# A change to a kernel

A Trainium2 kernel in Tile for eight cores. Each change is traced through the code before it is run; then its result is given, and at the end why.

## The inputs

From the reference program:

~~~python
kernel_name = 'mk_conv_preact_d2_conv_nchw512_d53f94'
~~~

The reference program's inputs, by name, type and shape, before any split over the cores:

~~~text
x: bfloat16 [2, 512, 64, 64]
L0_conv_ln_w: bfloat16 [512]
L0_conv_ln_b: bfloat16 [512]
L0_conv_in_proj_w: bfloat16 [2048, 512]
L0_conv_conv_w: bfloat16 [1024, 4]
L0_conv_conv_b: bfloat16 [1024]
L0_conv_x_proj_w: bfloat16 [64, 1024]
L0_conv_dt_proj_w: bfloat16 [1024, 32]
L0_conv_dt_proj_b: bfloat16 [1024]
L0_conv_A_log: bfloat16 [1024, 16]
L0_conv_D_skip: bfloat16 [1024]
L0_conv_out_proj_w: bfloat16 [512, 1024]
L1_conv_w_qkv: bfloat16 [1536, 512]
L1_conv_w_out: bfloat16 [512, 512]
L1_conv_b_out: bfloat16 [512]
~~~

## The kernel

This version passes the check below. Parts that the changes do not touch are left out, as marked.

~~~python
import concourse.bass as bass
import concourse.tile as tile
from contextlib import ExitStack
from concourse import mybir
from concourse.kernels.custom_comms.mesh import (
    tile_mesh_allgather_device,
    tile_mesh_alltoall_device,
)
BF = mybir.dt.bfloat16
F32 = mybir.dt.float32
H16 = mybir.dt.float16
ALU = mybir.AluOpType
AF = mybir.ActivationFunctionType
AX = mybir.AxisListType
RG = [list(range(8))]
L = 4096
T = 512
NCH = L // T
N = 16
NP = N // 2
CH = [(0, 1), (1, 2), (3, 2), (5, 2), (7, 1)]
def input_shard_spec():
    return {}
def kernel(tc, ins, outs):
    nc = tc.nc
    PE, V, S, G, SP = nc.tensor, nc.vector, nc.scalar, nc.gpsimd, nc.sync
    with tc.manual_schedule(engines={mybir.EngineType.Activation}):
        body(tc, nc, PE, V, S, G, SP, ins, outs)
def body(tc, nc, PE, V, S, G, SP, ins, outs):
# ... lines 30 to 36 left out
    def P0(n):
        return ins["L0_conv_" + n]
    def P1(n):
        return ins["L1_conv_" + n]
    with ExitStack() as top:
        cst = top.enter_context(tc.sbuf_pool(name="cst", bufs=1))
        misc = top.enter_context(tc.psum_pool(name="misc", bufs=2))
        dram = top.enter_context(tc.tile_pool(name="dram", bufs=2, space=bass.MemoryType.DRAM))
        alt = {"pool": None, "i": 0}
        def mps(shape, dt=F32):
            if alt["pool"] is not None:
                alt["i"] += 1
                if alt["i"] % 2:
                    return alt["pool"].tile(shape, dt, tag=alt["tag"], name="m")
            return misc.tile(shape, dt, tag="m", name="m")
        def ctile(shape, dt, name):
            return cst.tile(shape, dt, name=name)
        def rsqrt_eps(dst, src, tmp, eps):
            S.activation(tmp, src, AF.Ln, bias=eps)
            S.activation(dst, tmp, AF.Exp, scale=-0.5)
        def lnexp():
            S.preload_act_table_set("natural_log_exp_and_others")
        lnexp()
        late = {}
        bo = ctile([128, 4], F32, "bo")
        eps5 = ctile([128, 1], F32, "eps5")
# ... lines 63 to 69 stand in the diff
        pro = pro_st.enter_context(tc.sbuf_pool(name="pro", bufs=1, side="right"))
        with ExitStack() as ph1:
            big = ph1.enter_context(tc.sbuf_pool(name="big", bufs=1))
            ck = ph1.enter_context(tc.sbuf_pool(name="ck", bufs=2))
            wk = ph1.enter_context(tc.sbuf_pool(name="wk", bufs=3))
            psb = ph1.enter_context(tc.psum_pool(name="psb", bufs=2))
            psy = ph1.enter_context(tc.psum_pool(name="psy", bufs=1))
            ddr = ph1.enter_context(tc.tile_pool(name="ddr", bufs=1, space=bass.MemoryType.DRAM))
            alt["pool"] = psb
            alt["tag"] = "bp"
            def bt(shape, dt, name):
                return big.tile(shape, dt, name=name)
            xst = [ck.tile([128, 4, T], BF, name="xst", tag="xq", bufs=3) for _ in range(2)]
            xsv = x[bass.ds(bidx, 1), :, bass.ds((pid % 4) * 16, 16), :].rearrange("b (g p) h w -> p (b g) (h w)", p=128)
            for i in range(2):
                for hf in range(2):
                    SP.dma_start(out=xst[i][:, 2 * hf:2 * hf + 2, :], in_=xsv[:, 2 * hf:2 * hf + 2, i * T:(i + 1) * T])
            xv = x[bass.ds(bidx, 1), :, :, :].rearrange("b (g p) h w -> p (b g) (h w)", p=128)
            state = {p: {} for p in range(NCH)}
            st_c = {c: {} for c in range(len(CH))}
            def load(p):
# ... lines 91 to 97 stand in the diff
                         in_=P0("in_proj_w")[bass.ds(d0 + 1024, 256), :].rearrange("(k p) c -> p k c", p=128))
            load(0)
            V.memset(eps5[:], 1e-5)
            V.memset(ident[:], 1.0)
            G.affine_select(out=ident[:], in_=ident[:], pattern=[[-1, 128]], compare_op=ALU.is_equal,
                            fill=0.0, base=0, channel_multiplier=1)
            V.tensor_copy(identh[:], ident[:])
            V.memset(gm[:], 1.0 / 16.0)
            G.affine_select(out=gm[:], in_=gm[:], pattern=[[-16, 8], [0, 16]], compare_op=ALU.is_ge,
# ... lines 107 to 119 stand in the diff
                f = bt(shape, F32, name)
                V.tensor_copy(f[:], t[:])
                return t, f
            lnw_b, lnw = loadvec(P0("ln_w")[:].rearrange("(g p) -> p g", p=128), [128, 4], "lnw")
# ... lines 124 to 132 stand in the diff
                             in_=P0("dt_proj_w")[bass.ds(d0, 256), :].rearrange("(k p) r -> p k r", p=128))
            _, dtb = loadvec(P0("dt_proj_b")[bass.ds(d0, 256)].rearrange("(k p) -> p k", p=128), [128, 2], "dtb")
            _, alog = loadvec(P0("A_log")[bass.ds(d0, 256), :].rearrange("(k p) n -> p k n", p=128), [128, 2, N], "alog")
            _, dsk = loadvec(P0("D_skip")[bass.ds(d0, 256)].rearrange("(k p) -> p k", p=128), [128, 2], "dsk")
            bob = bt([128, 4], BF, "bob")
            SP.dma_start(out=bob[:], in_=P1("b_out")[:].rearrange("(g p) -> p g", p=128))
            V.tensor_copy(bo[:], bob[:])
            load(1)
            zt = ck.tile([128, 2, 8, 128], H16, name="zt", tag="dg", bufs=8)
            V.memset(zt[:], 0.0)
            dgd = []
            for j in range(NP):
                d_ = ddr.tile([128 * 2049], H16, name=f"dgd{j}")
# ... lines 146 to 153 stand in the diff
                    V.bn_stats(bst1[:, cb, i, :], xst[i][:, cb, :])
                V.bn_aggr(mv1[:, cb, :], bst1[:, cb, :, :])
            s3h = bt([128, 2, 2], F32, "s3h")
            for i in range(2):
                S.activation(junk[:], xst[i][:, 3, :], AF.Copy, accum_out=s3h[:, 0, i:i + 1])
                S.activation(junk[:], xst[i][:, 3, :], AF.Square, accum_out=s3h[:, 1, i:i + 1])
            s3 = bt([128, 2], F32, "s3")
            V.tensor_add(s3[:], s3h[:, :, 0], s3h[:, :, 1])
            sq1 = bt([128, 3], F32, "sq1")
            V.tensor_mul(sq1[:], mv1[:, :, 0], mv1[:, :, 0])
# ... lines 164 to 170 stand in the diff
                for i, s_ in enumerate(src_list):
                    PE.transpose(ps[0:s_.shape[1], i * 128:i * 128 + s_.shape[0]], s_, ident[0:s_.shape[0], 0:s_.shape[0]])
                for dst, sl in dst_list:
                    if eng == "v":
                        V.tensor_copy(dst, ps[sl])
                    else:
                        S.activation(dst, ps[sl], AF.Copy)
            wT = pro.tile([128, 4, 512], BF, name="wT")
            for cb in range(4):
                transpose_to([(wT[:, cb, :], (slice(None), slice(0, 512)))],
                             [wsrc[:, o, cb * 128:(cb + 1) * 128] for o in range(4)], "v" if cb % 2 else "s")
            wxpT = bt([128, 2, 64], H16, "wxpT")
            for k in range(2):
                transpose_to([(wxpT[:, k, :], (slice(None), slice(0, 64)))], [wxp[:, k * 128:(k + 1) * 128]], "v")
# ... lines 185 to 194 stand in the diff
                for j in range(4):
                    V.tensor_scalar(cdg[:, k, j, :], ident[:], cw[:, k, j:j + 1], None, ALU.mult)
                V.tensor_scalar(ddg[:, k, :], ident[:], dsk[:, k:k + 1], None, ALU.mult)
            selB = bt([128, N], H16, "selB")
            V.tensor_add(selB[:], ident[:, 32:48], ident[:, 96:112])
            selC = bt([128, N], H16, "selC")
            V.tensor_add(selC[:], ident[:, 48:64], ident[:, 112:128])
            hlast = bt([128, 2, N], BF, "hlast")
            V.memset(hlast[:], 0.0)
            def square(p, eng):
                xq = ck.tile([128, 4, T], BF, name="xq", tag="xq", bufs=3)
                xc = state[p]["xc"]
                if eng == "v":
                    V.tensor_mul(xq[:], xc[:], xc[:])
                else:
                    S.activation(xq[:], xc[:], AF.Square)
                state[p]["xq"] = xq
# ... lines 212 to 245 left out
            c3 = bt([128, 4], F32, "c3")
            def wscale():
# ... lines 248 to 255 left out
                V.tensor_scalar(c12[:], c12p[:], isb[0:2, :], None, ALU.mult)
                c3p = mps([128, 4])
                for o in range(4):
                    for cb in range(4):
                        PE.matmul(c3p[:, o:o + 1], wT[:, cb, o * 128:(o + 1) * 128], lnb_b[:, cb:cb + 1],
                                  start=cb == 0, stop=cb == 3)
                V.tensor_copy(c3[:], c3p[:])
            def ln_a(p):
                xc, xq = state[p]["xc"], state[p]["xq"]
                ps = mps([128, 4, 3])
                for tb in range(4):
                    for cb in range(4):
# ... lines 268 to 273 stand in the diff
                V.tensor_scalar(mu, ps[:, :, 0], O12[:, 0:1], None, ALU.add)
                V.scalar_tensor_tensor(nv, mu, -1.0, mu, ALU.mult, ALU.mult)
                V.scalar_tensor_tensor(nv, e2, O12[:, 1:2], nv, ALU.add, ALU.add)
                V.tensor_scalar(nv, nv, 0.0, None, ALU.max)
                state[p]["ts"] = ts
            def ln_b(p):
                ts = state[p]["ts"]
# ... lines 281 to 290 stand in the diff
            def ln_c(p):
# ... lines 292 to 307 stand in the diff
                for cb in range(4):
                    PE.matmul(q[:], wTs[:, cb, o * 128:(o + 1) * 128], s_["xr"][:, cb, :], start=cb == 0, stop=False)
                PE.matmul(q[:], c12[:, o * 128:(o + 1) * 128], s_["rw"][:], start=False, stop=True)
                return q
            def cstart(c):
# ... lines 313 to 340 stand in the diff
                    t_ = st_c[c]["xs"]
                    S.activation(t_[:, k, 0:W], t_[:, k, 0:W], AF.Silu)
            def silu_z(c):
                W = CH[c][1] * T
# ... lines 345 to 396 stand in the diff
                    d_ = st_c[c]["delta"][k]
                    S.activation(d_[:, 0:W], d_[:, 0:W], AF.Softplus)
                lnexp()
# ... lines 400 to 418 stand in the diff
                W = np_ * T
                tb = 4 * np_
                dg = ck.tile([128, 2, 8, 128], H16, name="dg", bufs=8)
                if direct:
                    for i in range(2):
                        n = 2 * j + i
                        G.affine_select(out=dg[:, i, 0:tb, :], in_=s_["bT"][:, 0:tb, n:n + 1].to_broadcast([128, tb, 128]),
                                        pattern=[[0, tb], [1, 128]], compare_op=ALU.is_equal, fill=0.0, base=0,
                                        channel_multiplier=-1)
                else:
                    dv = dgd[j][:].rearrange("(p f) -> p f", f=2049)[:, 0:2048].rearrange("p (i t f) -> p i t f", i=2, f=128)[:, :, 0:tb, 0]
                    for i in range(2):
                        SP.dma_start(out=dv[:, i, :], in_=s_["bT"][:, 0:tb, 2 * j + i])
                cbc = ck.tile([128, 2, 2 * T], BF, name="cbc", bufs=8)
                SP.dma_start(out=cbc[:, :, 0:W], in_=s_["cd"][2 * j:2 * j + 2, 0:W].partition_broadcast(128))
                if not direct:
                    rv = dgd[j][0:128 * 2048].rearrange("(p i t f) -> p i t f", i=2, f=128, t=8)
# ... lines 436 to 486 stand in the diff
                for g_ in range(4):
                    for b in range(2):
                        SP.dma_start(out=xo[:, g_, b, 0:np_, :],
# ... lines 490 to 611 stand in the diff
            alt["pool"] = ps2
            alt["tag"] = "m2"
            def wt(shape, dt, name):
                return w2.tile(shape, dt, name=name)
            wqkvT = wt([128, 4, 1536], H16, "wqkvT")
            wo2T = wt([128, 4, 512], BF, "wo2T")
            for j in range(4):
                ws = w2.tile([128, 4, 512], BF, name="ws", bufs=2)
                w_ = P1("w_qkv")[j * 512:(j + 1) * 512, :] if j < 3 else P1("w_out")[:, :]
                SP.dma_start(out=ws[:], in_=w_.rearrange("(o p) c -> p o c", p=128))
# ... lines 622 to 682 left out
            V.tensor_scalar(nm[:], nm[:], -1.0, None, ALU.mult)
            ek = wt([128, 8, T], H16, "ek")
            ctl = wt([128, 8, 66], F32, "ctl")
            ssum = wt([128, 8], F32, "ssum")
            for i in range(8):
                S.activation(ek[:, i, :], kf[:, i, :], AF.Exp, bias=nm[:, i:i + 1], accum_out=ssum[:, i:i + 1])
            ekT = wt([128, 2, 4, 512], H16, "ekT")
            for b in range(2):
                for tb in range(4):
                    pt = mps([128, 4, 128], H16)
                    for o in range(4):
# ... lines 694 to 699 stand in the diff
                    for tb in range(4):
                        PE.matmul(p[:], vT[:, b, tb, o * 128:(o + 1) * 128], ekT[:, b, tb, o * 128:(o + 1) * 128], start=tb == 0, stop=tb == 3)
                    V.tensor_mul(cx[:, o * 2 + b, :], p[:], hmask[:])
            ssa = wt([128, 8, 8], F32, "ssa")
            tile_mesh_allgather_device(tc, ssa[:], ssum[:], "R p f -> S p R f", replica_groups=RG)
            cxa = wt([128, 8, 1024], BF, "cxa")
            tile_mesh_allgather_device(tc, cxa[:], cx[:].rearrange("p a b -> p (a b)"), "R p f -> S p R f", replica_groups=RG)
            rs = wt([128, 8], F32, "rs")
            V.tensor_reduce(out=rs[:], in_=ssa[:].rearrange("p r f -> p f r"), axis=AX.X, op=ALU.add)
            V.reciprocal(rs[:], rs[:])
            cxs = wt([128, 1024], BF, "cxs")
# ... lines 711 to 736 left out
~~~

## The check

Each version is built for the chip and then run in the instruction-level simulator with its race detector on. The run must end, and the outputs must be finite and agree with the reference within bounds. A version can fail by a data race, a semaphore race, a deadlock, NaN or inf, wrong values, a read of memory that it has not written, or a refusal by the build. The simulator fills memory that was never written with NaN and refuses most reads of bytes that still belong to an earlier tile. Tile gives a tile its slot at its first write; tiles of one tag take their slots in the order in which the code first writes them, while other ready work may be reordered; a deadlock over slots is found when the kernel is built.

## Change 1, to the kernel above

~~~diff
--- before.py
+++ after.py
@@ -63,7 +63,6 @@
         ident = ctile([128, 128], BF, "ident")
         identh = ctile([128, 128], H16, "identh")
         gm = ctile([128, 128], F32, "gm")
-        hmask = ctile([128, 128], F32, "hmask")
         lp = top.enter_context(tc.sbuf_pool(name="late", bufs=1, side="right"))
         x2 = lp.tile([128, 4, 2, T], BF, name="x2")
         pro_st = ExitStack()
@@ -91,7 +90,7 @@
                 xc = ck.tile([128, 4, T], BF, name="xc")
                 SP.dma_start(out=xc[:], in_=xv[:, :, p * T:(p + 1) * T])
                 state[p]["xc"] = xc
-            wsrc = pro.tile([128, 4, 512], BF, name="wsrc")
+            wsrc = ck.tile([128, 4, 512], BF, name="wsrc", tag="xq", bufs=3)
             SP.dma_start(out=wsrc[:, 0:2, :],
                          in_=P0("in_proj_w")[bass.ds(d0, 256), :].rearrange("(k p) c -> p k c", p=128))
             SP.dma_start(out=wsrc[:, 2:4, :],
@@ -107,13 +106,10 @@
                             fill=0.0, base=0, channel_multiplier=1)
             G.affine_select(out=gm[:], in_=gm[:], pattern=[[16, 8], [0, 16]], compare_op=ALU.is_ge,
                             fill=0.0, base=15, channel_multiplier=-1)
-            o512 = bt([128, 128], F32, "o512")
+            o512 = pro.tile([128, 128], F32, name="o512")
             V.memset(o512[:], 1.0 / 512.0)
             onesh = bt([128, 128], H16, "onesh")
             V.memset(onesh[:], 1.0)
-            V.memset(hmask[:], 0.0)
-            V.memset(hmask[0:64, 0:64], 1.0)
-            V.memset(hmask[64:128, 64:128], 1.0)
             def loadvec(src, shape, name):
                 t = bt(shape, BF, name + "_b")
                 SP.dma_start(out=t[:], in_=src)
@@ -124,9 +120,9 @@
             lnb_b, lnb = loadvec(P0("ln_b")[:].rearrange("(g p) -> p g", p=128), [128, 4], "lnb")
             _, cw = loadvec(P0("conv_w")[bass.ds(d0, 256), :].rearrange("(k p) n -> p k n", p=128), [128, 2, 4], "cw")
             _, cb_ = loadvec(P0("conv_b")[bass.ds(d0, 256)].rearrange("(k p) -> p k", p=128), [128, 2], "cbias")
-            wxp = bt([64, 256], BF, "wxp")
+            wxp = pro.tile([64, 256], BF, name="wxp")
             SP.dma_start(out=wxp[:], in_=P0("x_proj_w")[:, bass.ds(d0, 256)])
-            wdt = bt([128, 2, 128], BF, "wdt")
+            wdt = pro.tile([128, 2, 128], BF, name="wdt")
             V.memset(wdt[:], 0.0)
             for q in range(2):
                 SP.dma_start(out=wdt[:, :, q * 64:q * 64 + 32],
@@ -146,8 +142,8 @@
                 SP.dma_start(out=d_[0:128 * 2048].rearrange("(p f) -> p f", f=2048), in_=zt[:].rearrange("p a b c -> p (a b c)"))
                 dgd.append(d_)
             stq = bt([128, 2, 4], F32, "stq")
-            bst1 = bt([128, 3, 2, 6], F32, "bst1")
-            mv1 = bt([128, 3, 2], F32, "mv1")
+            bst1 = pro.tile([128, 3, 2, 6], F32, name="bst1")
+            mv1 = pro.tile([128, 3, 2], F32, name="mv1")
             junk = psb.tile([128, T], F32, name="junk", tag="bp")
             for cb in range(3):
                 for i in range(2):
@@ -164,7 +160,7 @@
             V.tensor_copy(stq[:, 0, 0:3], mv1[:, :, 0])
             V.tensor_add(stq[:, 1, 0:3], mv1[:, :, 1], sq1[:])
             V.tensor_scalar(stq[:, :, 3], s3[:], 1.0 / 1024, None, ALU.mult)
-            sta1 = bt([128, 8, 8], F32, "sta1")
+            sta1 = pro.tile([128, 8, 8], F32, name="sta1")
             tile_mesh_allgather_device(tc, sta1[:], stq[:].rearrange("p a b -> p (a b)"), "R p f -> S p R f", replica_groups=RG)
             def transpose_to(dst_list, src_list, eng):
                 ps = mps([128, 128 * len(src_list)], BF)
@@ -185,10 +181,9 @@
             wdtT = bt([128, 2, 128], H16, "wdtT")
             for k in range(2):
                 transpose_to([(wdtT[:, k, :], (slice(None), slice(0, 128)))], [wdt[:, k, :]], "v")
-            aexp = bt([128, 2, N], F32, "aexp")
-            S.activation(aexp[:], alog[:], AF.Exp)
-            A = bt([128, 2, N], F32, "A")
-            V.tensor_scalar(A[:], aexp[:], -1.0, None, ALU.mult)
+            A = alog
+            S.activation(A[:], alog[:], AF.Exp)
+            V.tensor_scalar(A[:], A[:], -1.0, None, ALU.mult)
             cdg = bt([128, 2, 4, 128], H16, "cdg")
             ddg = bt([128, 2, 128], H16, "ddg")
             for k in range(2):
@@ -268,6 +263,9 @@
                         PE.matmul(ps[:, tb, 0:2], xc[:, cb, tb * 128:(tb + 1) * 128], scc[:, cb, 0:2], start=cb == 0, stop=cb == 3)
                     for cb in range(4):
                         PE.matmul(ps[:, tb, 2:3], xq[:, cb, tb * 128:(tb + 1) * 128], scc[:, cb, 2:3], start=cb == 0, stop=cb == 3)
+                state[p]["lps"] = ps
+            def ln_d(p):
+                ps = state[p]["lps"]
                 ts = wk.tile([128, 4, 4], F32, name="ts", bufs=2)
                 mu, e2, nv = ts[:, 0, :], ts[:, 1, :], ts[:, 2, :]
                 V.tensor_reduce(out=e2, in_=ps[:, :, 1:3], axis=AX.X, op=ALU.add)
@@ -281,10 +279,13 @@
                 mu, nv, r = ts[:, 0, :], ts[:, 2, :], ts[:, 3, :]
                 S.activation(nv, nv, AF.Ln, bias=eps5[:])
                 S.activation(r, nv, AF.Exp, scale=-0.5, bias=lsb[:])
+            def ln_e(p):
+                ts = state[p]["ts"]
+                mu, r = ts[:, 0, :], ts[:, 3, :]
                 rr2 = wk.tile([128, 4, 2], H16, name="rr2", bufs=2)
                 V.tensor_mul(rr2[:, :, 0], mu, r)
                 V.tensor_copy(rr2[:, :, 1], r)
-                dgr = wk.tile([128, 4, 128], H16, name="dgr", bufs=1)
+                dgr = wk.tile([128, 4, 128], H16, name="dgr", bufs=2)
                 for tb in range(4):
                     V.tensor_scalar(dgr[:, tb, :], identh[:], r[:, tb:tb + 1], None, ALU.mult)
                 state[p].update(rr2=rr2, dgr=dgr)
@@ -292,16 +293,20 @@
                 rr2, dgr = state[p]["rr2"], state[p]["dgr"]
                 rp = mps([128, T])
                 PE.matmul(rp[:], onesh[:], dgr[:].rearrange("p a b -> p (a b)"), start=True, stop=True)
-                rb = ck.tile([128, T], H16, name="rb", bufs=2)
-                S.activation(rb[:], rp[:], AF.Copy)
                 rwp = mps([2, T])
                 for tb in range(4):
                     PE.matmul(rwp[:, tb * 128:(tb + 1) * 128], rr2[:, tb, :], identh[:], start=True, stop=True)
-                rw = ck.tile([2, T], H16, name="rw", bufs=2)
-                S.activation(rw[:], rwp[:], AF.Copy)
+                def e():
+                    rb = ck.tile([128, T], H16, name="rb", bufs=2)
+                    S.activation(rb[:], rp[:], AF.Copy)
+                    rw = ck.tile([2, T], H16, name="rw", bufs=2)
+                    S.activation(rw[:], rwp[:], AF.Copy)
+                    state[p].update(rb=rb, rw=rw)
+                return e
+            def mkxr(p):
                 xr = ck.tile([128, 4, T], H16, name="xr", tag="xq", bufs=3)
-                V.tensor_tensor(xr[:], state[p]["xc"][:], rb[:].unsqueeze(1).to_broadcast([128, 4, T]), ALU.mult)
-                state[p].update(rw=rw, xr=xr)
+                V.tensor_tensor(xr[:], state[p]["xc"][:], state[p]["rb"][:].unsqueeze(1).to_broadcast([128, 4, T]), ALU.mult)
+                state[p].update(xr=xr)
             def inproj(p, o):
                 s_ = state[p]
                 q = mps([128, T])
@@ -313,28 +318,26 @@
                 s_ = st_c[c]
                 s_["xs"] = ck.tile([128, 2, 2 * T], H16, name="xs")
                 s_["zs"] = ck.tile([128, 2, 2 * T], H16, name="zs")
-            def xin(p):
-                s_ = state[p]
+            ev = {}
+            def mkxin(p):
                 xi = ck.tile([128, 2, T + 3], H16, name="xin")
                 if p == 0:
                     V.memset(xi[:, :, 0:3], 0.0)
                 else:
-                    V.tensor_copy(xi[:, :, 0:3], state[p - 1]["xin"][:, :, T:T + 3])
-                for o in range(2):
-                    q = inproj(p, o)
-                    S.activation(xi[:, o, 3:3 + T], q[:], AF.Identity, bias=c3[:, o:o + 1])
-                s_["xin"] = xi
-            def zin(c, i):
-                for k in range(2):
-                    q = inproj(CH[c][0] + i, 2 + k)
-                    S.activation(st_c[c]["zs"][:, k, i * T:(i + 1) * T], q[:], AF.Identity, bias=c3[:, 2 + k:3 + k])
-            def conv(c, i, fn=AF.Identity):
+                    S.activation(xi[:, :, 0:3], state[p - 1]["xin"][:, :, T:T + 3], AF.Copy)
+                state[p]["xin"] = xi
+            def xin(p, o):
+                q = inproj(p, o)
+                return lambda: S.activation(state[p]["xin"][:, o, 3:3 + T], q[:], AF.Identity, bias=c3[:, o:o + 1])
+            def zin(c, i, k):
+                q = inproj(CH[c][0] + i, 2 + k)
+                return lambda: S.activation(st_c[c]["zs"][:, k, i * T:(i + 1) * T], q[:], AF.Identity, bias=c3[:, 2 + k:3 + k])
+            def conv(c, i, k, fn=AF.Identity):
                 xi = state[CH[c][0] + i]["xin"]
-                for k in range(2):
-                    q = mps([128, T])
-                    for j in range(4):
-                        PE.matmul(q[:], cdg[:, k, j, :], xi[:, k, j:j + T], start=j == 0, stop=j == 3)
-                    S.activation(st_c[c]["xs"][:, k, i * T:(i + 1) * T], q[:], fn, bias=cb_[:, k:k + 1])
+                q = mps([128, T])
+                for j in range(4):
+                    PE.matmul(q[:], cdg[:, k, j, :], xi[:, k, j:j + T], start=j == 0, stop=j == 3)
+                return lambda: S.activation(st_c[c]["xs"][:, k, i * T:(i + 1) * T], q[:], fn, bias=cb_[:, k:k + 1])
             def silu_x(c):
                 W = CH[c][1] * T
                 for k in range(2):
@@ -345,52 +348,61 @@
                 for k in range(2):
                     t_ = st_c[c]["zs"]
                     S.activation(t_[:, k, 0:W], t_[:, k, 0:W], AF.Silu)
-                lnexp()
-            def xproj(c):
+            def xproj(c, i):
+                s_ = st_c[c]
+                if i == 0:
+                    s_["xd"] = ck.tile([64, 2 * T], H16, name="xd", tag="sm", bufs=2)
+                xs = s_["xs"]
+                q = mps([64, T])
+                for k in range(2):
+                    PE.matmul(q[:], wxpT[:, k, :], xs[:, k, i * T:(i + 1) * T], start=k == 0, stop=k == 1)
+                def e():
+                    S.activation(s_["xd"][:, i * T:(i + 1) * T], q[:], AF.Copy)
+                    if i == CH[c][1] - 1:
+                        xgather(c)
+                return e
+            def xgather(c):
                 p0, np_ = CH[c]
                 s_ = st_c[c]
-                xs = s_["xs"]
-                xd = ck.tile([64, 2 * T], H16, name="xd", bufs=1)
-                for i in range(np_):
-                    q = mps([64, T])
-                    for k in range(2):
-                        PE.matmul(q[:], wxpT[:, k, :], xs[:, k, i * T:(i + 1) * T], start=k == 0, stop=k == 1)
-                    S.activation(xd[:, i * T:(i + 1) * T], q[:], AF.Copy)
                 agd = dram.tile([8, 64, np_ * T], H16, name=f"agd{np_}")
-                tile_mesh_allgather_device(tc, agd[:], xd[:, 0:np_ * T], "R p c -> S R p c", replica_groups=RG, stream="xd")
+                tile_mesh_allgather_device(tc, agd[:], s_["xd"][:, 0:np_ * T], "R p c -> S R p c", replica_groups=RG, stream="xd")
                 pd = ck.tile([128, 2, 2 * T], H16, name="pd", bufs=1)
                 SP.dma_start(out=pd[:, :, 0:np_ * T],
                              in_=agd[bass.ds(bidx * 4, 4), :, :].rearrange("(j r) p c -> (r p) j c", j=2))
                 s_.update(pd=pd)
-            def bcmm(c):
-                p0, np_ = CH[c]
+            def bmm(c):
+                np_ = CH[c][1]
                 s_ = st_c[c]
                 pd = s_["pd"]
-                W = np_ * T
-                bT = ck.tile([128, 8, N], H16, name="bT", bufs=1)
                 q = mps([128, 8, N])
                 for tb in range(4 * np_):
                     for j in range(2):
                         PE.matmul(q[:, tb, :], pd[:, j, tb * 128:(tb + 1) * 128], selB[:], start=j == 0, stop=j == 1)
-                S.activation(bT[:, 0:4 * np_, :], q[:, 0:4 * np_, :], AF.Copy)
-                cc = ck.tile([N, 2 * T], BF, name="cc", bufs=1)
-                for i in range(np_):
-                    q = mps([N, T])
-                    for j in range(2):
-                        PE.matmul(q[:], selC[:], pd[:, j, i * T:(i + 1) * T], start=j == 0, stop=j == 1)
-                    S.activation(cc[:, i * T:(i + 1) * T], q[:], AF.Copy)
-                cd = dram.tile([N, 2 * T], BF, name="cd")
-                SP.dma_start(out=cd[:, 0:W], in_=cc[:, 0:W])
-                s_.update(bT=bT, cd=cd)
-            def dtmm(c, k, fn=AF.Identity):
-                s_ = st_c[c]
-                delta = ck.tile([128, 2 * T], F32, name="delta", bufs=3)
-                for i in range(CH[c][1]):
-                    q = mps([128, T])
-                    for j in range(2):
-                        PE.matmul(q[:], wdtT[:, k, :], s_["pd"][:, j, i * T:(i + 1) * T], start=j == 0, stop=j == 1)
-                    S.activation(delta[:, i * T:(i + 1) * T], q[:], fn, bias=dtb[:, k:k + 1])
-                s_.setdefault("delta", []).append(delta)
+                s_["bT"] = ck.tile([128, 8, N], H16, name="bT", bufs=1)
+                return lambda: S.activation(s_["bT"][:, 0:4 * np_, :], q[:, 0:4 * np_, :], AF.Copy)
+            def cmm(c, i):
+                np_ = CH[c][1]
+                s_ = st_c[c]
+                pd = s_["pd"]
+                if i == 0:
+                    s_["cc"] = ck.tile([N, 2 * T], BF, name="cc", tag="sm", bufs=2)
+                q = mps([N, T])
+                for j in range(2):
+                    PE.matmul(q[:], selC[:], pd[:, j, i * T:(i + 1) * T], start=j == 0, stop=j == 1)
+                def e():
+                    S.activation(s_["cc"][:, i * T:(i + 1) * T], q[:], AF.Copy)
+                    if i == np_ - 1:
+                        s_["cd"] = dram.tile([N, 2 * T], BF, name="cd")
+                        SP.dma_start(out=s_["cd"][:, 0:np_ * T], in_=s_["cc"][:, 0:np_ * T])
+                return e
+            def dtmm(c, k, i, fn=AF.Identity):
+                s_ = st_c[c]
+                if i == 0:
+                    s_.setdefault("delta", []).append(ck.tile([128, 2 * T], F32, name="delta", bufs=3))
+                q = mps([128, T])
+                for j in range(2):
+                    PE.matmul(q[:], wdtT[:, k, :], s_["pd"][:, j, i * T:(i + 1) * T], start=j == 0, stop=j == 1)
+                return lambda: S.activation(s_["delta"][k][:, i * T:(i + 1) * T], q[:], fn, bias=dtb[:, k:k + 1])
             def splus(c):
                 W = CH[c][1] * T
                 for k in range(2):
@@ -400,19 +412,21 @@
             def mkdu(c, k):
                 s_ = st_c[c]
                 W = CH[c][1] * T
-                du = ck.tile([128, 2 * T], H16, name="du", bufs=1)
+                du = ck.tile([128, 2 * T], H16, name="du", tag="sm", bufs=2)
                 V.tensor_mul(du[:, 0:W], s_["delta"][k][:, 0:W], s_["xs"][:, k, 0:W])
-                s_["du"] = du
+                s_.setdefault("du", []).append(du)
             def mkduT(c, k):
                 s_ = st_c[c]
                 np_ = CH[c][1]
-                du = s_["du"]
-                duT = ck.tile([128, 8, 128], H16, name="duT", bufs=4)
+                du = s_["du"][k]
                 pt = mps([128, 8, 128], H16)
                 for tb in range(4 * np_):
                     PE.transpose(pt[:, tb, :], du[:, tb * 128:(tb + 1) * 128], identh[:])
-                S.activation(duT[:, 0:4 * np_, :], pt[:, 0:4 * np_, :], AF.Copy)
-                s_.setdefault("duT", []).append(duT)
+                def e():
+                    duT = ck.tile([128, 8, 128], H16, name="duT", bufs=3)
+                    S.activation(duT[:, 0:4 * np_, :], pt[:, 0:4 * np_, :], AF.Copy)
+                    s_.setdefault("duT", []).append(duT)
+                return e
             def bcl(c, j, direct=False):
                 p0, np_ = CH[c]
                 s_ = st_c[c]
@@ -436,51 +450,56 @@
                     SP.dma_start(out=dg[:, :, 0:tb, :], in_=rv[:, :, 0:tb, :])
                 s_.setdefault("dg", []).append(dg)
                 s_.setdefault("cbc", []).append(cbc)
+            pend = []
+            ys = {}
+            def flush():
+                c, k, n, g_ = pend.pop(0)
+                np_ = CH[c][1]
+                if n == 0:
+                    ys[c, k] = y = psy.tile([128, 2 * T], F32, name="y")
+                    for i in range(np_):
+                        PE.matmul(y[:, i * T:(i + 1) * T], ddg[:, k, :], st_c[c]["xs"][:, k, i * T:(i + 1) * T], start=True, stop=False)
+                y = ys[c, k]
+                for i in range(np_):
+                    PE.matmul(y[:, i * T:(i + 1) * T], ident[:], g_[:, i * T:(i + 1) * T], start=False, stop=n == N - 1)
+                if n == N - 1:
+                    gate(c, k)
+            def gate(c, k):
+                np_ = CH[c][1]
+                s_ = st_c[c]
+                W = np_ * T
+                yg = ck.tile([128, 2, T], BF, name="yg")
+                V.tensor_mul(yg[:, 0:np_, :], ys[c, k][:, 0:W].rearrange("p (i t) -> p i t", t=T),
+                             s_["zs"][:, k, 0:W].rearrange("p (i t) -> p i t", t=T))
+                ya = ck.tile([128, 8, np_, 64], BF, name=f"ya{np_}")
+                tile_mesh_alltoall_device(tc, ya[:], yg[:, 0:np_, :], "R p k (S f) -> S p R k f", replica_groups=RG, stream="ya")
+                s_.setdefault("ya", []).append(ya)
             def main(c, hooks):
-                p0, np_ = CH[c]
+                np_ = CH[c][1]
                 s_ = st_c[c]
                 W = np_ * T
-                s_["ya"] = []
-                step = 0
-                for k in range(2):
-                    y = psy.tile([128, 2 * T], F32, name="y")
-                    for i in range(np_):
-                        PE.matmul(y[:, i * T:(i + 1) * T], ddg[:, k, :], s_["xs"][:, k, i * T:(i + 1) * T], start=True, stop=False)
-                    pend = []
-                    def flush():
-                        m, g_ = pend.pop(0)
-                        for i in range(np_):
-                            PE.matmul(y[:, i * T:(i + 1) * T], ident[:], g_[:, i * T:(i + 1) * T], start=False, stop=m == N - 1)
-                    for n in range(N):
-                        for f in hooks.get(step, ()):
-                            f()
-                        step += 1
-                        if n % 2 == 0:
-                            hp = wk.tile([128, 2, 2 * T], BF, name="hp", bufs=2)
-                        dg = s_["dg"][n // 2]
-                        bp = psb.tile([128, 2 * T], F32, name="bp", tag="bp")
-                        for tb in range(4 * np_):
-                            PE.matmul(bp[:, tb * 128:(tb + 1) * 128], s_["duT"][k][:, tb, :], dg[:, n % 2, tb, :],
-                                      start=True, stop=True)
-                        a = wk.tile([128, 2 * T], F32, name="a", bufs=3)
-                        S.activation(a[:, 0:W], s_["delta"][k][:, 0:W], AF.Exp, scale=A[:, k, n:n + 1])
-                        h = hp[:, n % 2, 0:W]
-                        V.tensor_tensor_scan(h, a[:, 0:W], bp[:, 0:W], hlast[:, k, n:n + 1], ALU.mult, ALU.add)
-                        g = wk.tile([128, 2 * T], BF, name="g", bufs=3)
-                        G.tensor_tensor(g[:, 0:W], h, s_["cbc"][n // 2][:, n % 2, 0:W], ALU.mult)
-                        pend.append((n, g))
-                        if len(pend) > 2:
-                            flush()
-                        if n % 2 == 1:
-                            G.tensor_copy(hlast[:, k, n - 1:n + 1], hp[:, :, W - 1])
-                    while pend:
+                for st in range(2 * N):
+                    k, n = st // N, st % N
+                    for f in hooks.get(st, ()):
+                        f()
+                    if n % 2 == 0:
+                        hp = wk.tile([128, 2, 2 * T], BF, name="hp", bufs=2)
+                    dg = s_["dg"][n // 2]
+                    bp = psb.tile([128, 2 * T], F32, name="bp", tag="bp")
+                    for tb in range(4 * np_):
+                        PE.matmul(bp[:, tb * 128:(tb + 1) * 128], s_["duT"][k][:, tb, :], dg[:, n % 2, tb, :],
+                                  start=True, stop=True)
+                    if len(pend) >= 3:
                         flush()
-                    yg = ck.tile([128, 2, T], BF, name="yg")
-                    V.tensor_mul(yg[:, 0:np_, :], y[:, 0:W].rearrange("p (i t) -> p i t", t=T),
-                                 s_["zs"][:, k, 0:W].rearrange("p (i t) -> p i t", t=T))
-                    ya = ck.tile([128, 8, np_, 64], BF, name=f"ya{np_}")
-                    tile_mesh_alltoall_device(tc, ya[:], yg[:, 0:np_, :], "R p k (S f) -> S p R k f", replica_groups=RG, stream="ya")
-                    s_["ya"].append(ya)
+                    a = wk.tile([128, 2 * T], F32, name="a", bufs=4)
+                    S.activation(a[:, 0:W], s_["delta"][k][:, 0:W], AF.Exp, scale=A[:, k, n:n + 1])
+                    h = hp[:, n % 2, 0:W]
+                    V.tensor_tensor_scan(h, a[:, 0:W], bp[:, 0:W], hlast[:, k, n:n + 1], ALU.mult, ALU.add)
+                    g = wk.tile([128, 2 * T], BF, name="g", bufs=4)
+                    G.tensor_tensor(g[:, 0:W], h, s_["cbc"][n // 2][:, n % 2, 0:W], ALU.mult)
+                    pend.append((c, k, n, g))
+                    if n % 2 == 1:
+                        G.tensor_copy(hlast[:, k, n - 1:n + 1], hp[:, :, W - 1])
             def xoload(c):
                 p0, np_ = CH[c]
                 xo = ck.tile([128, 4, 2, 2, 64], BF, name="xo", bufs=1)
@@ -490,122 +509,152 @@
                                      in_=x[b, g_ * 128:(g_ + 1) * 128, :, :].rearrange("p (c s) w -> p c s w", s=8)[:, p0:p0 + np_, bass.ds(pid, 1), :]
                                      .rearrange("p c s w -> p c (s w)"))
                 st_c[c]["xo"] = xo
-            def post(c):
+            def post(c, b):
                 p0, np_ = CH[c]
                 ya, xo = st_c[c]["ya"], st_c[c]["xo"]
                 woT = late["woT"]
                 W = np_ * 64
-                for b in range(2):
-                    p = mps([128, 4, 128])
-                    for o in range(4):
-                        for i in range(8):
-                            k, r = i // 4, i % 4
-                            PE.matmul(p[:, o, 0:W], woT[:, 2 * r + k, o * 128:(o + 1) * 128],
-                                      ya[k][:, 4 * b + r, :, :].rearrange("p i f -> p (i f)"),
-                                      start=i == 0, stop=i == 7)
-                    V.tensor_add(x2[:, :, b, p0 * 64:p0 * 64 + W], p[:, :, 0:W],
-                                 xo[:, :, b, 0:np_, :].rearrange("p g i f -> p g (i f)"))
+                p = mps([128, 4, 128])
+                for o in range(4):
+                    for i in range(8):
+                        k, r = i // 4, i % 4
+                        PE.matmul(p[:, o, 0:W], woT[:, 2 * r + k, o * 128:(o + 1) * 128],
+                                  ya[k][:, 4 * b + r, :, :].rearrange("p i f -> p (i f)"),
+                                  start=i == 0, stop=i == 7)
+                return lambda: V.tensor_add(x2[:, :, b, p0 * 64:p0 * 64 + W], p[:, :, 0:W],
+                                            xo[:, :, b, 0:np_, :].rearrange("p g i f -> p g (i f)"))
             def open_late():
                 alt["pool"] = None
                 pro_st.close()
                 lq = ph1.enter_context(tc.sbuf_pool(name="lq", bufs=1, side="right", reuse_waits="tile"))
                 late["woT"] = lq.tile([128, 8, 512], BF, name="woT")
             def wload(hf):
-                late["ws"] = ck.tile([128, 4, 512], BF, name="ws", tag="xq", bufs=3)
-                SP.dma_start(out=late["ws"][:], in_=P0("out_proj_w")[:, hf * 512:(hf + 1) * 512].rearrange("(o p) c -> p o c", p=128))
+                late["ws", hf] = ck.tile([128, 4, 512], BF, name="ws", tag="xq", bufs=3)
+                SP.dma_start(out=late["ws", hf][:], in_=P0("out_proj_w")[:, hf * 512:(hf + 1) * 512].rearrange("(o p) c -> p o c", p=128))
             def wtr(i):
-                transpose_to([(late["woT"][:, i, :], (slice(None), slice(0, 512)))],
-                             [late["ws"][:, o, i % 4 * 128:(i % 4 + 1) * 128] for o in range(4)], "s")
+                ps = mps([128, 512], BF)
+                for o in range(4):
+                    PE.transpose(ps[:, o * 128:(o + 1) * 128], late["ws", i // 4][:, o, i % 4 * 128:(i % 4 + 1) * 128], ident[:])
+                return lambda: S.activation(late["woT"][:, i, :], ps[:], AF.Copy)
+            def now(f):
+                f()
             ln_a(0)
+            ln_d(0)
             wscale()
             ln_b(0)
-            ln_c(0)
+            ln_e(0)
+            now(ln_c(0))
+            mkxr(0)
             cstart(0)
-            xin(0)
-            conv(0, 0, AF.Silu)
-            xproj(0)
-            zin(0, 0)
+            mkxin(0)
+            for o in range(2):
+                now(xin(0, o))
+            for k in range(2):
+                now(conv(0, 0, k, AF.Silu))
+            now(xproj(0, 0))
+            for k in range(2):
+                now(zin(0, 0, k))
             silu_z(0)
+            lnexp()
+            load(2)
             square(1, "v")
-            ln_a(1)
-            ln_b(1)
-            ln_c(1)
-            bcmm(0)
-            dtmm(0, 0, AF.Softplus)
-            dtmm(0, 1, AF.Softplus)
+            square(2, "v")
+            for p in (1, 2):
+                ln_a(p)
+                ln_d(p)
+            for p in (1, 2):
+                ln_b(p)
+                ln_e(p)
+            for p in (1, 2):
+                now(ln_c(p))
+            now(bmm(0))
+            now(cmm(0, 0))
+            for k in range(2):
+                now(dtmm(0, k, 0, AF.Softplus))
             lnexp()
-            mkdu(0, 0)
-            mkduT(0, 0)
-            bcl(0, 0, True)
-            bcl(0, 1, True)
+            for k in range(2):
+                mkdu(0, k)
+                now(mkduT(0, k))
+                if k == 0:
+                    bcl(0, 0, True)
+                    bcl(0, 1, True)
             for j in range(2, NP):
                 bcl(0, j)
-            mkdu(0, 1)
-            mkduT(0, 1)
             open_late()
-            for c in range(len(CH)):
-                hooks = {}
-                def at(s_, f, *a):
-                    hooks.setdefault(s_, []).append(lambda: f(*a))
-                if c + 1 < len(CH):
-                    d = c + 1
-                    q0, nq = CH[d]
-                    at(0, cstart, d)
-                    if c == 0:
-                        q1 = q0 + 1
-                        at(0, load, q1)
-                        at(0, xin, q0)
-                        at(1, zin, d, 0)
-                        at(1, square, q1, "s")
-                        at(2, ln_a, q1)
-                        at(3, conv, d, 0)
-                        at(5, ln_b, q1)
-                        at(7, ln_c, q1)
-                        at(9, xin, q1)
-                        at(10, zin, d, 1)
-                        at(11, conv, d, 1)
-                        at(12, silu_x, d)
-                        at(12, xproj, d)
-                        at(12, silu_z, d)
-                        b_ = 18
-                    else:
+            NC_ = len(CH)
+            with tc.manual_schedule(engines={mybir.EngineType.PE, mybir.EngineType.DVE}):
+                for c in range(NC_):
+                    hooks, first = {}, {}
+                    def at(s_, f, *a):
+                        hooks.setdefault(s_, []).append(lambda: f(*a))
+                    def unit(s_, f, *a, lag=1):
+                        box = []
+                        hooks.setdefault(s_, []).append(lambda: box.append(f(*a)))
+                        first.setdefault(s_ + lag, []).append(lambda: box[0]())
+                    d, e = c + 1, c + 2
+                    if d < NC_:
+                        q0, nq = CH[d]
+                        w = 3 if c == 0 else 0
+                        at(3, cstart, d)
                         for i in range(nq):
                             q = q0 + i
-                            at(0, load, q)
-                            at(i, square, q, "s")
-                            at(1 + i, ln_a, q)
-                            at(3 + i, ln_b, q)
-                            at(5 + i, ln_c, q)
-                            at(7 + 2 * i, xin, q)
-                            at(8 + 2 * i, zin, d, i)
-                            at(9 + 2 * i, conv, d, i)
-                        at(12, silu_x, d)
-                        at(12, silu_z, d)
-                        at(13, xproj, d)
-                        b_ = 16
-                    at(b_, bcmm, d)
-                    for j in range(NP):
-                        at(b_ + 1, bcl, d, j)
-                    at(b_ + 1, dtmm, d, 0)
-                    at(b_ + 2, dtmm, d, 1)
-                    at(b_ + 3, splus, d)
-                    at(b_ + 4, mkdu, d, 0)
-                    at(b_ + 6, mkduT, d, 0)
-                    at(b_ + 7, mkdu, d, 1)
-                    at(b_ + 9, mkduT, d, 1)
-                if c == 1:
-                    for i in range(8):
-                        if i % 4 == 0:
-                            at(15 + 2 * i, wload, i // 4)
-                        at(17 + i + 5 * (i // 4), wtr, i)
-                    at(25, xoload, 0)
-                    at(30, post, 0)
-                if c >= 2:
-                    at(1, xoload, c - 1)
-                    at(10, post, c - 1)
-                main(c, hooks)
-            xoload(len(CH) - 1)
-            post(len(CH) - 1)
+                            at(i, mkxr, q)
+                            at(3 + 2 * i, mkxin, q)
+                            for o in range(2):
+                                unit(3 + 2 * i + o, xin, q, o)
+                                unit(7 + 2 * i + o, conv, d, i, o)
+                                unit(14 + 2 * i + o, zin, d, i, o)
+                        at(11, silu_x, d)
+                        at(11, lnexp)
+                        for i in range(nq):
+                            unit(12 + i, xproj, d, i)
+                        unit(18 + w, bmm, d)
+                        for i in range(nq):
+                            unit(19 + w + i, cmm, d, i)
+                        for j in range(NP):
+                            at(22 + w if j else 21 + w, bcl, d, j)
+                        for k in range(2):
+                            for i in range(nq):
+                                unit(21 + w + 2 * k + i, dtmm, d, k, i)
+                        at(25 + w, silu_z, d)
+                        at(25 + w, splus, d)
+                        for k in range(2):
+                            at(25 + w + k, mkdu, d, k)
+                            unit(27 + w // 3 + k, mkduT, d, k)
+                    if e < NC_:
+                        r0, nr = CH[e]
+                        for i in range(nr):
+                            r_ = r0 + i
+                            at(2 + i, load, r_)
+                            at(8 + 10 * i, square, r_, "s")
+                            at(17 + 3 * i, ln_a, r_)
+                            at(18 + 3 * i, ln_d, r_)
+                            at(26 + w, ln_b, r_)
+                            at(26 + w, ln_e, r_)
+                            unit(29 + i, ln_c, r_)
+                    if c == 1:
+                        for i in range(8):
+                            if i % 4 == 0:
+                                at(19 + 2 * (i // 4), wload, i // 4)
+                            unit(22 + i, wtr, i)
+                        at(24, xoload, 0)
+                    if c == 2:
+                        for b in range(2):
+                            unit(b, post, 0, b)
+                        at(3, xoload, 1)
+                        for b in range(2):
+                            unit(11 + 2 * b, post, 1, b)
+                    if c > 2:
+                        at(0, xoload, c - 1)
+                        for b in range(2):
+                            unit(11 + 2 * b, post, c - 1, b)
+                    main(c, {q: first.get(q, []) + hooks.get(q, []) for q in range(2 * N)})
+                while pend:
+                    flush()
+                xoload(NC_ - 1)
+                for b in range(2):
+                    now(post(NC_ - 1, b))
+            late["x2"] = x2
         with ExitStack() as ph2:
             w2 = ph2.enter_context(tc.sbuf_pool(name="w2", bufs=1))
             ps2 = ph2.enter_context(tc.psum_pool(name="ps2", bufs=5))
@@ -694,6 +743,10 @@
                         PE.transpose(pt[:, o, :], ek[:, o * 2 + b, tb * 128:(tb + 1) * 128], identh[:])
                     S.activation(ekT[:, b, tb, :], pt[:].rearrange("p a b -> p (a b)"), AF.Copy)
             cx = wt([128, 8, 128], BF, "cx")
+            hmask = wt([128, 128], F32, "hmask")
+            V.memset(hmask[:], 0.0)
+            V.memset(hmask[0:64, 0:64], 1.0)
+            V.memset(hmask[64:128, 64:128], 1.0)
             for b in range(2):
                 for o in range(4):
                     p = mps([128, 128])
~~~

### Trace

1. Hunks in order.
- `hmask` leaves `cst` and reappears in `w2` just after `cx`.
- `wsrc` moves from `pro` to `ck` tag `xq` (3 slots).
- `o512`, `wxp`, `wdt`, `bst1`, `mv1` and `sta1` move from `big` to `pro`.
- `A` becomes `alog`, computed in place.
- `ln_a`/`ln_b` split into `ln_a`, `ln_d`, `ln_b`, `ln_e`; `dgr` goes to 2 slots.
- `ln_c`, `xin`, `zin`, `conv`, `xproj`, `bmm`, `cmm`, `dtmm`, `mkduT`, `post` and `wtr` return their evacuation as a closure.
- `xd`, `cc` and `du` share tag `sm` (2 slots); `duT` drops 4→3; `a` and `g` rise 3→4.
- `pend` and `ys` live across chunks; `flush` and `gate` are hoisted.
- The hook schedule is rewritten, with PE and DVE also under `manual_schedule`.

2. Moved constants. `pro` opens before `o512` and closes in `open_late`. The printed readers of `wxp` and `wdt` are prologue transposes, those of `bst1` and `mv1` prologue statistics. Readers of `o512` and `sta1` are in omitted lines, which sit before the main loop. `hmask` is fully zeroed and its two blocks set to one before its multiply. `S.activation(A[:], alog[:], AF.Exp)` followed by the negation is elementwise in place, and `alog` has no other printed reader. All of these close.

3. Space, in bytes per partition with 32-byte padding.
- `cst`: −512. `big`: −512 −512 −512 −160 −32 −256 −128 −128 = −2240.
- `ck`: `sm` 6144→4096, `duT` 8192→6144, so −4096.
- `wk`: `dgr` +1024, `a` +4096, `g` +2048, so +7168.
- The left side therefore grows by 320. `lq` stays at 8192 for `woT`, although `pro` is now about 6 KiB.

New peak: `ck` 149824, `wk` 35008, `cst` about 1088, `x2` 8192, `lq` 8192, printed `big` with `wTs` and `c12` taken at 4096 and 1024 about 9600. That gives about 211900 against the 208 KiB (212992) the Trainium skill's SBUF page leaves usable. Small omitted tiles decide the remaining 1 KiB; a refusal for space cannot be excluded, but the printed sum fits.

4. Can tag `xq` deadlock? First writes: xst0, xst1, wsrc, xq0, xr0, xq1, xq2, xr1, xr2, xq3, xq4, xr3, xr4, xq5, xq6, ws0, ws1, xr5, xr6, xq7, xr7. The call of `square(0)` is omitted and taken to precede `ln_a(0)`.
- xq1 takes wsrc's slot after the `wT` transposes; xq2 takes xq0's after `ln_a(0)`; xr1 takes xr0's after `zin(0,0,1)`.
- Main 0: xq3 at step 8 needs xq2, read by prologue `ln_a(2)`. xq4 at 18 needs xr1, last read at step 15. xr3 in the next chunk needs xr2, last read at 17.
- Main 1: xq6 at 18 needs xr3 (step 15), ws0 at 19 needs xr4 (17), ws1 at 21 needs xq5 (`ln_a(5)` at 17).
- Main 2: xr6 at step 1 needs ws0, last read by `wtr(3)` at 25 of main 1.

Every release lies earlier in program order.

5. Tag `sm`: xd, cc, du0, du1, xd'. `du0` takes `xd` after its gather, `du1` takes `cc` after the copy to `cd`, and the next `xd` takes `du0` after `mkduT`. In main 0 `mkdu(1,0)` and `mkduT(1,0)` both fall on step 28; the loop registers `mkdu` first. Closed.

6. Three-slot `duT` and `delta`. With chunk 0's two tiles live, chunk 1's k=0 tile takes the third slot, and its k=1 tile takes chunk 0's k=0 slot. That slot is last used at step 15, while the new `duT` is written at step 30 and the new `delta` after step 26. One chunk later k=0 reuses the previous chunk's k=1, and k=1 reuses the current k=0, free after 15. Closed.

7. Are any closures dropped? `main` reads only keys 0–31. Latest evacuations: `ln_c` at 30 gives 31; `mkduT` in main 0 at 29 gives 30; `wtr(7)` at 29 gives 30. None reaches 32.

8. Are keys set before they are read? `cd` is set by the last `cmm` evacuation, in main 0 at 22+1+1 = 24; `first` runs before `hooks`, and `bcl(1,0)` is at 24. The last `dtmm` is at 27 and evacuates at 28, ahead of `splus` in the same step. The last `conv` at 10 evacuates at 11 before `silu_x`. `mkxin(2)` at 5 follows the evacuation of `xin(1,1)`, also at 5. `rb` of p3 and p4 is set at 30 and 31 and read by `mkxr` in the next main. The chain is complete.

9. `misc` has two PSUM slots. Does deferred evacuation ever need three?
- Main 0, step 29: `mkduT(1,1)`, then `rp` and `rwp` of `ln_c(3)`. `rp` takes the slot evacuated at the start of 29; `rwp` needs the `mkduT` evacuation queued at 30. PE therefore waits on a later ACT instruction.
- ACT reaches it through `ln_b`, whose inputs are ready from steps 18 and 21, and `a` of step 29, whose slot was released by scan 25. Scan 25 needs bp 25, already issued. The evacuation needs transposes ahead of `rwp` and a `duT` slot free since step 15.
- Main 1, step 29: `rp`, `rwp`, then `wtr(7)`, which waits for the `rb` copy. The path is the same, with no dependence on bp 29.

These are stalls, not cycles.

10. Carried `pend`. Step s flushes item s−3 after its bp. Step 18 flushes n=15 of k=0 and queues `gate`; step 19 starts the next `y`, waiting for that DVE multiply. DVE reaches the gate after scan 17, and its `g` inputs come from step 15 and earlier. For k=1 the gate falls on step 2 of the next main: `zs(c)` still holds its slot, and `zs(c+2)` is first written after step 14. Four `g` slots cover three pending plus one new. The last items drain before the final `post`.

11. `post` and `ya`. `post(0)` in main 2 follows gate (0,1) at step 2 of main 1. `post(1)` at 11 and 13 follows gate (1,1) at step 2. `ya2` of chunk 2 is first needed at step 18, after those reads. `xo` for chunk 1 loads at 3, after the second add at step 2. No core's step 2 depends on another core's step 11, so there is no cross-core ring.

12. `xc`, `xin`, `dg`. load(3) and load(4) at 2 and 3 follow `mkxr(1)` and `mkxr(2)` at 0 and 1. `xin` of p2 replaces p0, already convolved and copied. `dg[0]` is free after step 17 and reloaded at 24 in main 0 or 21 later; the other tiles' load completion waits for releases through step 31, with the consumer in the next main.

13. ACT tables: `silu_x` is followed by `lnexp`, and `silu_z` by `splus`, which ends with `lnexp`, all before that step's Exp. New operands are legal: PSUM is read only by ACT and DVE, and Pool receives no PSUM operand. How nested `manual_schedule` combines engine sets is not printed, and the Trainium skill does not say.

14. Weighing: the riskiest access is `rwp` at step 29, closed by the `mkduT` evacuation standing first in step 30 on an ACT queue that needs nothing from the blocked PE. No certain fault was found. The remaining doubt is SBUF space within about 1 KiB, then a slot cycle in omitted prologue lines. The forecast is a pass.

Verdict before the run: it passes the check (chance of passing: 76 in 100).

### Result

The version passed the check.

## Why change 1 passed

A near version deadlocked:

~~~text
concourse.bass_interp.DeadlockException: Deadlock detected!
Tile dg_2155 (needed by I-2160, InstDMACopy from kernel.py::450) is waiting for a slot of tag 'dg' (without tag= or offset=, a tile's tag is its name) of pool 'ck' (bufs=8); all of that tag's slots are held by dg_1306, dg_1312, dg_2089, dg_2125, dg_2131, dg_2137, dg_2143, dg_2149.
Tile m_2408 (needed by I-2409, InstMatmult from kernel.py::537) is waiting for a slot of tag 'm' (without tag= or offset=, a tile's tag is its name) of pool 'misc' (bufs=2); all of that tag's slots are held by m_2401, m_2403.
[cut]
~~~

From that version to this one (the hunks that bear on the fault; 3 others are left out):

~~~diff
--- before.py
+++ after.py
@@ -297,11 +297,11 @@
                 for tb in range(4):
                     PE.matmul(rwp[:, tb * 128:(tb + 1) * 128], rr2[:, tb, :], identh[:], start=True, stop=True)
-                state[p].update(rp=rp, rwp=rwp)
-            def ln_f(p):
-                rb = ck.tile([128, T], H16, name="rb", bufs=2)
-                S.activation(rb[:], state[p]["rp"][:], AF.Copy)
-                rw = ck.tile([2, T], H16, name="rw", bufs=2)
-                S.activation(rw[:], state[p]["rwp"][:], AF.Copy)
-                state[p].update(rb=rb, rw=rw)
+                def e():
+                    rb = ck.tile([128, T], H16, name="rb", bufs=2)
+                    S.activation(rb[:], rp[:], AF.Copy)
+                    rw = ck.tile([2, T], H16, name="rw", bufs=2)
+                    S.activation(rw[:], rwp[:], AF.Copy)
+                    state[p].update(rb=rb, rw=rw)
+                return e
             def mkxr(p):
                 xr = ck.tile([128, 4, T], H16, name="xr", tag="xq", bufs=3)
@@ -587,5 +585,5 @@
             with tc.manual_schedule(engines={mybir.EngineType.PE, mybir.EngineType.DVE}):
                 for c in range(NC_):
-                    hooks = {}
+                    hooks, first = {}, {}
                     def at(s_, f, *a):
                         hooks.setdefault(s_, []).append(lambda: f(*a))
@@ -593,10 +591,10 @@
                         box = []
                         hooks.setdefault(s_, []).append(lambda: box.append(f(*a)))
-                        hooks.setdefault(s_ + lag, []).insert(0, lambda: box[0]())
+                        first.setdefault(s_ + lag, []).append(lambda: box[0]())
                     d, e = c + 1, c + 2
                     if d < NC_:
                         q0, nq = CH[d]
                         w = 3 if c == 0 else 0
-                        at(0, cstart, d)
+                        at(3, cstart, d)
                         for i in range(nq):
                             q = q0 + i
@@ -634,6 +632,5 @@
                             at(26 + w, ln_b, r_)
                             at(26 + w, ln_e, r_)
-                            at(29 + i, ln_c, r_)
-                            at(30 + i, ln_f, r_)
+                            unit(29 + i, ln_c, r_)
                     if c == 1:
                         for i in range(8):
@@ -652,5 +649,5 @@
                         for b in range(2):
                             unit(11 + 2 * b, post, c - 1, b)
-                    main(c, hooks)
+                    main(c, {q: first.get(q, []) + hooks.get(q, []) for q in range(2 * N)})
                 while pend:
                     flush()
~~~

The tightest place is main 1, step 29. After `open_late`, `mps` draws only from `misc` (two slots). Step 29 issues `ln_c(5)`, which fills both with `rp` and `rwp`, then `wtr(7)` (key 22+7), which needs a third. ACT must copy `rp` or `rwp` out before it waits on `wtr(7)`.

The passing version makes both evacuations units. `first.setdefault(s_ + lag, []).append(lambda: box[0]())` keeps registration order, and `unit(29 + i, ln_c, r_)` is registered ahead of the `wtr` units, so step 30 copies `rp` and `rwp` first.

The near version queued `ln_f(5)` as an ordinary hook at 30, while `hooks.setdefault(s_ + lag, []).insert(0, lambda: box[0]())` put `wtr(7)`'s copy ahead of it. In-order ACT then waits for a transpose that waits for slots only the later copies release. The message shows this: m_2408, for I-2409, a matmul instruction at the line of `PE.transpose` in `wtr`; holders m_2401 and m_2403 fit `rp` and `rwp`, since tiles and instructions share one numbering here and `ln_c` makes a tile, one matmul, a tile and four matmuls, which ends just before m_2408. The `dg` wait likely follows: PE stops before bp 29, so the current chunk's last two `dg` tiles stay held.

The deciding rule, two slots against program order on ACT and PE, comes from code and message. The build stops, so nothing reaches a chip.

The trace in hindsight. The forecast was right. Step 9 decided it: "`rp`, `rwp`, then `wtr(7)`, which waits for the `rb` copy" is the very place where the near version locked. It closed that with "The path is the same" and did not name the registration order in `first` that puts the `rb` copy before `wtr(7)`'s; step 14 ranked main 0's `rwp` as riskier. The recounted sums hold, including `ck` 149824 and `wk` 35008. The pass settles the space doubt of step 3 and shows that the nested schedule of step 13 is accepted. Steps 2, 3, 4 and 13 rested partly on left-out lines or unprinted builder behaviour.

To carry over. When evacuations are deferred to a later step on an in-order engine, list that step's evacuations in queue order beside the order in which PE takes the PSUM slots. The copy that frees a slot must precede any copy that waits for the slot's next user.
